# A change to a kernel

A Trainium2 kernel in raw Bass. Each change is traced through the code before it is run; then its result is given, and at the end why.

## The inputs

From the reference program:

~~~python
kernel_name = 'mk_prb_d1_jaxref_r8_8b0793'
~~~

The reference program's inputs, by name, type and shape:

~~~text
L0_attn_x: float32 [8, 512, 128]
L0_attn_Wq_down: float32 [128, 1024]
L0_attn_Wk_down: float32 [128, 1024]
L0_attn_Wv_down: float32 [128, 1024]
L0_attn_Wq_up_c: float32 [64, 4]
L0_attn_Wq_up_e: float32 [64, 4]
L0_attn_Wk_up_c: float32 [64, 4]
L0_attn_Wk_up_e: float32 [64, 4]
L0_attn_Wv_up: float32 [64, 8]
L0_attn_Wc: float32 [128, 128]
L0_ffn_Wqkv: float32 [6, 128, 3072]
L0_ffn_q_scale: float32 [6, 64]
L0_ffn_k_scale: float32 [6, 64]
L0_ffn_Wo: float32 [6, 1024, 128]
L0_ffn_ln_g: float32 [6, 128]
L0_ffn_ln_b: float32 [6, 128]
L0_ffn_W1: float32 [6, 128, 682]
L0_ffn_b1: float32 [6, 682]
L0_ffn_W2: float32 [6, 341, 128]
L0_ffn_b2: float32 [6, 128]
~~~

## The kernel

This version passes the check below. Parts that the changes do not touch are left out, as marked.

~~~python
import math
from contextlib import ExitStack
import numpy as np
import concourse.bass as bass
from concourse import mybir
F32, F32R, BF16 = mybir.dt.float32, mybir.dt.float32r, mybir.dt.bfloat16
ACT = mybir.ActivationFunctionType
ALU = mybir.AluOpType
AX = mybir.AxisListType
P = 128
B, T, C = 8, 512, 128
TT = T // P
NTOK = B * T
HEADS, DA, LAT = 16, 8, 64
DEPTH, D, WIN = 6, 64, 32
HP = HEADS // 2
# ... lines 17 to 19 left out
MASKED = -1.0e30
# ... lines 21 to 23 left out
def shape_constants():
# ... lines 25 to 31 left out
    power = ((t - T // 2) / (WIN // 2)).astype(f32)
# ... lines 33 to 50 left out
    row, key = np.arange(P), np.arange(2 * WIN)
    q = row % WIN
    ok = (key[None] >= q[:, None]) & (key[None] <= q[:, None] + WIN)
    first = ok & (key[None] >= WIN)
    lmask = np.stack([np.tile(np.where(np.concatenate([m, ok], 1), 0.0, MASKED), (1, HP // 2)) for m in (first, ok)], 1)
    tri = np.where(np.arange(P)[None] <= np.arange(P)[:, None], 0.0, MASKED)
    bf = mybir.dt.np(BF16)
    return {
        "c_rot": rot, "c_crot": crot, "c_lmask": lmask.astype(bf), "c_tri": tri.astype(bf),
# ... lines 60 to 66 left out
def build(nc, ins, out, layers=DEPTH):
    ctx = ExitStack()
    with ctx:
# ... lines 70 to 81 left out
        identb = sb("identb", [P], BF16)
        lmask = sb("lmask", [2, HP * 2 * WIN], BF16)
# ... lines 84 to 88 left out
        wo_bd = sb("wo_bd", [HP, 2, C])
        wvo = sb("wvo", [HEADS, C])
# ... lines 91 to 97 left out
        xs = sb("xs", [WIN + T])
        xwin = sb("xwin", [TT, 2, 4, P], F32R)
        p2 = sb("p2", [2, HP, 2, 2 * WIN], F32R)
        ptT = sb("ptT", [2, HP, P], F32R)
        ssq, lnb, rn = sb("ssq", [2, 2, 16]), sb("lnb", [2, 2, 16]), sb("rn", [2, 2, 16])
        smax, ssum, srec = sb("smax", [2, HP]), sb("ssum", [2, HP]), sb("srec", [2, HP])
# ... lines 104 to 113 left out
        ysb = take(2, 8, HEADS * WIN)
        sqb, t12 = take(4, 512), take(2, 2, 512)
        qn = take(4, 512)
        dd, pT = take(2, 512), take(2, 512)
        xw = take(TT, 2, C)
        qbd = take(2, HP, 4, 2, WIN)
        kT = take(HP, WIN + T)
# ... lines 121 to 123 left out
        wqk_raw, wv_raw = take(2 * INNER), take(HP, C)
# ... lines 125 to 130 left out
        assert at[0] <= AREA - 4096 - HP * (WIN + T)
# ... lines 132 to 146 left out
        wd = area[:, NTOK:NTOK + 3 * HP * P].rearrange("p (a b c) -> p a b c", a=3, b=HP)
        xtok = area[:, 0:NTOK].rearrange("p (n c) -> p n c", c=C)
        lx = xn_all.rearrange("p (b t) -> p b t", t=T)
        final = area[:, AREA - 2 * NTOK:AREA].rearrange("p (s b t c) -> p s b t c", s=2, b=B, t=TT)
        lnm, lnv, lnr = sb("lnm", [NTOK // P]), sb("lnv", [NTOK // P]), sb("lnr", [NTOK // P])
        mlp = p2[:, :, :, :, :].rearrange("p a b c d -> p (a b c d)").rearrange("p (s e t) -> p s e t", s=2, e=2)
        mlp_hi, mlp_lo = mlp[:, 0], mlp[:, 1]
        split_qk = mlp
        stacks = xwin[:, :, :, :, :].rearrange("p a b c d -> p (a b c d)").rearrange("p (s g t) -> p s g t", s=2, g=4)
        qm = xwin[:, :, :, :, :].rearrange("p a b c d -> p (a b c d)").rearrange("p (n x t) -> p n x t", n=4, x=2)
        stack_q = wqk_hi[:, :].rearrange("p (g t) -> p g t", g=4)
        stack_k = wqk_lo[:, :].rearrange("p (g t) -> p g t", g=4)
        mrows = ptT[:, :, 0:2, :]
        xs_hi, xs_lo = xwin[:, :, 0, 0, :], xwin[:, :, 1, 0, :]
        chunks = [stacks[:, i // 4, i % 4, :] for i in range(8)]
        chunks += [ptT[:, i // 2, 4 * (i % 2):4 * (i % 2) + 4, :].rearrange("p a b -> p (a b)") for i in range(4)]
        uu_hi = [chunks[0:3], chunks[3:6]]
        uu_lo = [chunks[6:9], chunks[9:12]]
# ... lines 165 to 171 stand in the diff
            "ln0_mean", "ln0_sq", "ln0_rstd", "ln0_x", "xn_tr", "xT_ready", "xs_zero",
            "rows_set", "rows_out0", "rows_out1", "qk_out", "mx_out", "v32_zero", "v32_set", "nmx_zero", "c_proj", "c_half", "c_rope", "c_split",
            "stack_q0", "stack_q1", "stack_q2", "stack_q3", "stack_k0", "stack_k1", "stack_k2", "stack_k3", "qm_ready", "v_mm", "v_half",
            "rows_read", "rows_read_act", "c_s1", "c_mt", "c_mh", "mrow0", "mrow1", "mrow2", "mrow3",
            "c_s2", "c_exp", "c_sel", "c_pv", "c_perm", "c_inv", "c_yraw", "yT_ready", "ca_mm", "res_in", "ca_out",
            "kT_zero", "w_split", "w_split_h", "w_split_a", "rots_ready", "wvo_mm", "wvo_ready", "xs_part", "xs_lower", "xs_high", "xs_ready",
            "proj", "sq", "rotd", "ssq", "ssq_raw", "guard_set", "ln_part", "rn", "add", "qn", "tr", "ev", "score",
            "smax", "sub", "masked", "exp", "ssum", "srec", "pn", "pt", "ptev", "yy", "yev",
            "xwt", "xwev", "oo", "xupd",
            "lx", "lx_zero", "lmean", "ldif", "lsq", "lvar", "lln", "lrs", "xn", "bias", "b1_ready", "mhi", "mlo", "gate", "gelu", "aa",
            "uu", "uh", "ul", "w2_split", "down", "mx",
            "f_in", "f_tr", "f_sum", "f_out",
        )}
        block = ctx.enter_context(nc.Block())
# ... lines 186 to 193 left out
        def behind(t, i, part, lag):
            s = t - lag
            if (part == 0 and s < 0) or (part == 2 and s >= 2 * TT):
                return None
            return s % TT, i + s // TT
# ... lines 199 to 224 left out
        def rows_banks(*op):
            first = 2 * (turn[op] % 2)
            return banks[:, first:first + 2, :]
# ... lines 228 to 231 left out
        def _(sp):
# ... lines 233 to 235 left out
            for dst, name in ((ident, "c_id"), (identb, "c_idb"), (tri, "c_tri"), (krows, "c_rows"), (perm, "c_perm"), (avg, "c_avg")):
                sp.dma_start(dst[:, :], ins[name]).then_inc(S["const"], 16)
            sp.dma_start(lmask[:, :, :], ins["c_lmask"]).then_inc(S["const"], 16)
# ... lines 239 to 318 left out
        def _(pe):
            def mm(o, a, b, start=True, stop=True):
                return nc.tensor.matmul(o, a, b, start=start, stop=stop, skip_group_check=True)
            def split3(o, a_hi, a_lo, b_hi, b_lo):
                mm(o, a_hi, b_hi, True, False)
                mm(o, a_hi, b_lo, False, False)
                return mm(o, a_lo, b_hi, False, True)
            pe.wait_ge(S["const"], 9 * 16)
            for b in range(B):
                if b == 4:
                    pe.wait_ge(S["c_weights"], 8 * 16)
                    for i, (up, n) in enumerate(((upq, 16), (upk, 16), (upv, 8))):
                        for hp in range(HP):
                            m = mm(ps[4 + i][:, hp * 2 * n:(hp + 1) * 2 * n], wd[:, i, hp, :],
# ... lines 333 to 337 left out
                for t in range(TT):
                    m = nc.tensor.transpose(ps[b % 4][:, t * P:(t + 1) * P], xtok[:, b * TT + t, :], ident[:, :])
# ... lines 340 to 347 left out
            def project_causal(a, side):
                o = free_banks("rope", a, side)
                for i in range(2):
                    mm(o[:, i, :], wcomb[:, 2 * side + i, :], xT[:, a * T:(a + 1) * T]).then_inc(S["c_proj"], 1)
            def causal_values(a):
                o = free_banks("v", a)
                for t in range(TT):
                    m = mm(o[:, 0, t * P:(t + 1) * P], xT[:, a * T + t * P:a * T + (t + 1) * P], wcomb[:, 4, :])
# ... lines 356 to 360 left out
            def move_sums(a, j):
                o = free_banks("perm", a, j)
                pe.wait_ge(S["c_yraw"], 2 * a + j + 1)
                mm(o[:, 0, :], perm, yraw).then_inc(S["c_perm"], 1)
            def causal_out(a):
                o = free_banks("out", a)
                pe.wait_ge(S["yT_ready"], 2 * a + 2)
                for t in range(TT):
                    mm(o[:, 0, t * P:(t + 1) * P], yT[:, 0, t * P:(t + 1) * P], wc[:, 0, :], True, False)
                    m = mm(o[:, 0, t * P:(t + 1) * P], yT[:, 1, t * P:(t + 1) * P], wc[:, 1, :], False, True)
                m.then_inc(S["ca_mm"], 1)
            def rows_of_scores(n, u):
# ... lines 373 to 377 left out
                keys, queries = (qt + 1) * P, slice(qt * P, (qt + 1) * P)
                low, high = slice(0, 64), slice(64, P)
                for g, rows in ((0, low), (1, high)):
                    mm(o[:, g, 0:keys], qm[rows, n % 4, x, queries], stack_k[rows, hg, 0:keys], True, False)
                for g, rows in ((0, low), (1, high)):
                    mm(o[:, g, queries], identb[rows, :], tri[rows, :], False, False)
                for g, rows in ((0, low), (1, high)):
                    mm(o[:, g, queries], identb2[rows, :], tri2[rows, :], False, True).then_inc(S["c_s1"], 1)
            def columns_of_scores(n, p):
# ... lines 387 to 390 left out
                o = ps[4 + 2 * p % 3], ps[4 + (2 * p + 1) % 3]
                low, high = slice(0, 64), slice(64, P)
                blocks = (((0, 0),), ((1, 0),), ((2, 0), (3, 2 * P)))[T_]
                for kt, c0 in blocks:
                    for g, rows in ((0, low), (1, high)):
                        m = mm(o[g][:, c0:c0 + T - kt * P], stack_k[rows, hg, kt * P:(kt + 1) * P], qm[rows, n % 4, x, kt * P:T],
                               c0 == 0, True)
                        if kt == blocks[-1][0]:
                            m.then_inc(S["c_s2"], 1)
            def weigh_causal(n):
# ... lines 401 to 405 left out
                for kt in range(TT):
                    pe.wait_ge(S["c_sel"], 4 * n + kt + 1)
                    e, c0 = ((et0, 0), (et1, 0), (et2, 0), (et2, 2 * P))[kt]
                    for r in range(4):
                        m = mm(ps[7][32 * r:32 * r + 32, kt * P:T], v32[:, a % 2, (kt * 4 + r) * 2 + hg // 2, hg % 2, :],
                               e[:, n % 2, r, c0:c0 + T - kt * P], hg % 2 == 0 and kt == 0, hg % 2 == 1 and kt == 3)
# ... lines 412 to 451 left out
            with pe.Fori(0, layers) as l:
                def mean(b):
# ... lines 454 to 456 left out
                    mm(ps[b % 4][:, :], avg[:, :], lx[:, b, :]).then_inc(S["lmean"], 1)
                def variance(b):
# ... lines 459 to 461 left out
                    mm(ps[4 + b % 4][:, :], avg[:, :], lx[:, b, :]).then_inc(S["lvar"], 1)
                pe.wait_ge(S["gelu"], l * (3 * B))
                def step(t, i, part):
                    def g_of(bt):
                        return l * B + bt
                    def join_weights():
# ... lines 468 to 474 left out
                        for j in range(2):
                            hp = 2 * t + j
                            m = mm(mbank[:, j * 256:(j + 1) * 256], wv_raw[:, hp, :],
                                   wo_bd[:, hp, :, :].rearrange("p a b -> p (a b)"))
                        m.then_inc(S["wvo_mm"], 1)
                    def project(c):
                        if not (v := behind(t, i, part, 0)):
                            return
                        tt, bt = v
                        if c == 0:
                            pe.wait_ge(S["xs_ready"], g_of(bt) * 4 + tt + 1)
                        if part == 0 and t == 0:
                            pe.wait_ge(S["w_split"], 8 * l + 2 * c + 2)
                        g = g_of(bt) * 16 + (4 * tt + c)
                        pe.wait_ge(S["sq"], g)
                        pe.wait_ge(S["rotd"], g)
                        w = slice(c * 512, (c + 1) * 512)
                        split3(pj[c % 2][:, :], xs_hi[:, tt, :], xs_lo[:, tt, :], wqk_hi[:, w], wqk_lo[:, w])\
                            .then_inc(S["proj"], 1)
                    def turn_qk(c):
                        if not (v := behind(t, i, part, 1)):
                            return
                        tt, bt = v
                        g = g_of(bt) * 16 + (4 * tt + c)
                        pe.wait_ge(S["qn"], g + 7)
                        if c == 3:
# ... lines 501 to 527 stand in the diff
                            return
                        tt, bt = v
# ... lines 530 to 537 stand in the diff
                        if not (v := behind(t, i, part, lag)):
                            return
                        tt, bt = v
                        m_ = g_of(bt) * 8 + 2 * tt + wp
                        pe.wait_ge(S["ptev"], m_ + 1)
                        pe.wait_ge(S["xwev"], g_of(bt) * 4 + tt + 1)
                        pe.wait_ge(S["yev"], m_)
                        for part_ in range(2):
                            cols = slice(256 * part_, 256 * part_ + 256)
                            for w2_ in range(2):
                                keys = slice(64 * w2_, 64 * w2_ + 64)
                                m = mm(ybank[w2_][:, cols], xw[keys, tt, wp, :], pT[keys, wp, cols])
                                if part_:
                                    m.then_inc(S["yy"], 1)
                    def windows():
                        if not (v := behind(t, i, part, 1)):
                            return
                        tt, bt = v
                        g = g_of(bt) * 4 + tt
                        pe.wait_ge(S["ev"], g * 4 + 3)
                        for wp in range(2):
                            m = nc.tensor.transpose(rbank[:, wp * P:(wp + 1) * P], xs[:, tt * P + wp * WIN:(tt + 1) * P + wp * WIN],
                                                    ident[:, :])
                        m.then_inc(S["xwt"], 1)
                    def project_out(wp):
                        for lag, k in OUT_PARTS[wp]:
                            v = behind(t, i, part, lag)
                            if not v or v[0] % 2 == 0:
                                continue
                            tt, bt = v
                            hf = tt // 2
                            if k == 0:
# ... lines 570 to 576 stand in the diff
                    if part == 2 and t == LAG + 2 * TT - 1:
                        pe.wait_ge(S["rotd"], (l + 1) * (16 * B) + 1)
                        pe.wait_ge(S["sq"], (l + 1) * (16 * B) + 1)
                        pe.wait_ge(S["ev"], (l + 1) * (16 * B))
                        pe.wait_ge(S["masked"], (l + 1) * (8 * B))
                        for b in range(4):
                            mean(b)
# ... lines 584 to 595 stand in the diff
                pipeline(pe, step)
                for b in range(4):
                    if b == 3:
                        pe.wait_ge(S["xupd"], (l + 1) * (2 * B))
                    variance(b)
                    mean(b + 4)
                for b in range(4, B):
                    variance(b)
                pe.wait_ge(S["ldif"], (l + 1) * B)
                pe.wait_ge(S["w1_loaded"], (l + 1) * 16)
                pe.wait_ge(S["w_loaded2"], (l + 1) * (9 * 16))
                for c, (f0, fn) in enumerate(FCH):
                    for j, f in ((c, f0), (3 + c, FF + f0)):
                        m = mm(ps[3][0:fn, j:j + 1], w1[:, f:f + fn], lng[:, 1:2])
                m.then_inc(S["bias"], 1)
                def down(n, e):
                    pe.wait_ge(S["ul"], n * 3 + 3)
                    pe.wait_ge(S["mx"], n - 1 if e else n)
                    for c, (f0, fn) in enumerate(FCH):
                        mm(ps[6 + e][:, :], w2_hi[0:fn, c, :], uu_hi[e][c][0:fn], c == 0, False)
                        mm(ps[6 + e][:, :], w2_hi[0:fn, c, :], uu_lo[e][c][0:fn], False, False)
                        m = mm(ps[6 + e][:, :], w2_lo[0:fn, c, :], uu_hi[e][c][0:fn], False, c == 2)
                    m.then_inc(S["down"], 1)
                def mlp_pair(n0, first):
                    for e in range(2):
                        n = n0 + e
                        pe.wait_ge(S["mlo"], n + 1)
                        for c, (f0, fn) in enumerate(FCH):
                            pe.wait_ge(S["gelu"], (n - 1) * 3 + c + 1 if not first or e else n * 3)
                            f = slice(FF + f0, FF + f0 + fn)
                            split3(ps[c][0:fn, :], w1_hi[:, f], w1_lo[:, f], mlp_hi[:, e, :], mlp_lo[:, e, :])\
                                .then_inc(S["gate"], 1)
                        pe.wait_ge(S["uu"], n * 3)
                        for c, (f0, fn) in enumerate(FCH):
                            if first and e == 0:
# ... lines 631 to 634 left out
                            f = slice(f0, f0 + fn)
                            split3(ps[3 + c][0:fn, :], w1_hi[:, f], w1_lo[:, f], mlp_hi[:, e, :], mlp_lo[:, e, :])\
                                .then_inc(S["aa"], 1)
                        if e and first:
                            pe.wait_ge(S["lln"], (l + 1) * B)
                            pe.wait_ge(S["w2_split"], 2 * l + 2)
                        if e or not first:
# ... lines 642 to 649 left out
            for b in range(B):
                pe.wait_ge(S["mx"], (layers - 1) * B + (b + 1 if b < 6 else B))
                for t in range(TT):
                    c0 = b * T + t * P
                    m = nc.tensor.transpose(ps[b][:, t * P:(t + 1) * P], xT[:, c0:c0 + P], ident[:, :])
                m.then_inc(S["f_tr"], 1)
        @block.scalar
        def _(act):
            def copy(o, i):
                return nc.scalar.activation(o, i, ACT.Copy)
            nc.scalar.preload_act_table_set("natural_log_exp_and_others")
            act.wait_ge(S["eps_set"], 1)
            def turned_tokens(b):
                act.wait_ge(S["xn_tr"], b + 1)
                copy(xT[:, b * T:(b + 1) * T], ps[b % 4][:, :]).then_inc(S["xT_ready"], 1)
            for q in range(4):
# ... lines 666 to 671 left out
                tiles = slice(8 * q, 8 * q + 8)
# ... lines 673 to 682 left out
            for i in range(2):
                act.wait_ge(S["wcomb_mm"], i + 1)
                src = ps[4 + i][:, 0:256].rearrange("p (h s d) -> p h s d", h=HEADS, s=2)
                for s in range(2):
                    copy(wcomb[:, 2 * i + s, :].rearrange("p (h d) -> p h d", h=HEADS), src[:, :, s, :])\
                        .then_inc(S["wcomb_ready"], 1)
            act.wait_ge(S["wcomb_mm"], 3)
            copy(wcomb[:, 4, :].rearrange("p (r g d) -> p g r d", r=4, g=4),
                 ps[6][:, 0:128].rearrange("p (g r d) -> p g r d", g=4, r=4)).then_inc(S["wcomb_ready"], 1)
            for side in range(2):
                copy(split_qk[:, side, 0, :], krows[:, side:side + 1].to_broadcast([P, T])).then_inc(S["rows_set"], 1)
            def exp_pair(n, p):
# ... lines 695 to 699 left out
                for g in range(2):
                    act.wait_ge(S["c_s2"], 12 * n + 2 * p + g + 1)
                    nc.scalar.activation((et0, et1, et2)[T_][:, n % 2, 2 * g + x, :], ps[4 + (2 * p + g) % 3][:, 0:w], ACT.Exp)\
                        .then_inc(S["c_exp"], 1)
            def heads_of_max(n):
# ... lines 705 to 707 left out
                copy(mrows[0:32, n % 2, 0, :], rows_banks("max", n)[0:32, 0, 0:P]).then_inc(S["c_mh"], 1)
            def weighed_causal(a, j):
                act.wait_ge(S["c_pv"], 4 * (4 * a + 2 * j + 2))
                need(act, "yT_ready", 2 * a + j)
                copy(yraw, ps[7][:, :]).then_inc(S["c_yraw"], 1)
# ... lines 713 to 718 left out
            def heads_of_turned(a, side):
# ... lines 720 to 722 left out
                copy(split_qk[:, side, 0, :], ra[:, side, :]).then_inc(S["c_split"], 1)
            def values_out(a):
# ... lines 725 to 728 left out
                copy(v32[:, a % 2, :, 0, 0:DA], cols[:, :, 0, :]).then_inc(S["v_half"], 1)
                act.wait_ge(S["v_half"], a + 1)
                copy(v32[:, a % 2, :, 1, 2 * DA:3 * DA], cols[:, :, 1, :]).then_inc(S["rows_read_act"], 1)
# ... lines 732 to 753 left out
            def heads_of_weights(l):
                act.wait_ge(S["w_loaded"], (l + 1) * (5 * 16))
                for c in range(4):
                    w = slice(c * 512, (c + 1) * 512)
                    copy(wqk_hi[:, w], wqk_raw[:, w]).then_inc(S["w_split_h"], 1)
# ... lines 759 to 761 left out
            with act.Fori(0, layers) as l:
                def heads_of_tokens(tt, bt):
                    g = (l * B + bt) * 4 + tt
                    act.wait_ge(S["xs_part"], g + 1)
                    c0 = WIN + tt * P
                    copy(xs_hi[:, tt, :], xs[:, c0:c0 + P]).then_inc(S["xs_high"], 1)
# ... lines 768 to 771 left out
                def step(t, i, part):
                    def g_of(bt):
                        return l * B + bt
                    def joined_weights():
# ... lines 776 to 778 left out
                        copy(wvo[:, 4 * t:4 * t + 4, :], mbank[:, :].rearrange("p (a b) -> p a b", a=4))\
                            .then_inc(S["wvo_ready"], 1)
                    def square(c):
                        if not (v := behind(t, i, part, 0)):
                            return
                        tt, bt = v
                        g = g_of(bt) * 16 + (4 * tt + c)
                        act.wait_ge(S["proj"], g + 1)
                        act.wait_ge(S["ssq_raw"], g + 1 - c % 2)
                        nc.scalar.activation(sqb[:, c, :], pj[c % 2][:, :], ACT.Square).then_inc(S["sq"], 1)
                    def norms(lag, half):
                        if not (v := behind(t, i, part, lag)):
                            return
                        tt, bt = v
                        n = (g_of(bt) * 4 + tt) * 2 + half
# ... lines 794 to 800 left out
                        act.wait_ge(S["qn"], (g_of(bt) * 16 + 4 * tt + 2 * half))
                        nc.scalar.activation(rn[:, tt % 2, half, :], lnb[:, tt % 2, half, :], ACT.Exp, scale=-0.5)\
                            .then_inc(S["rn"], 1)
                    def turned_qk(c):
                        if not (v := behind(t, i, part, 1)):
                            return
                        tt, bt = v
                        act.wait_ge(S["tr"], g_of(bt) * 16 + (4 * tt + c) + 4)
                        if part == 0 and t == 1:
                            act.wait_ge(S["kT_zero"], 1)
                        if c == 0:
                            act.wait_ge(S["score"], (g_of(bt) * 4 + tt) * 2)
                        src = rbank[:, :].rearrange("p (j w q) -> p j w q", j=4, w=4)
                        if c < 2:
                            for h2 in range(2):
                                r = slice(64 * h2, 64 * h2 + 64)
                                m = copy(qbd[r, tt % 2, 4 * c:4 * c + 4, :, h2, :], src[r])
                        else:
                            m = copy(kT[:, 4 * (c - 2):4 * (c - 2) + 4, WIN + tt * P:WIN + (tt + 1) * P],
                                     rbank[:, :].rearrange("p (j q) -> p j q", j=4))
                        m.then_inc(S["ev"], 1)
                    def exp(lag, wp):
                        if not (v := behind(t, i, part, lag)):
                            return
                        tt, bt = v
                        act.wait_ge(S["sub"], g_of(bt) * 8 + 2 * tt + wp + 1)
                        nc.scalar.activation(dd[:, wp, :], dd[:, wp, :], ACT.Exp).then_inc(S["exp"], 1)
                    def mask_ahead(lag, wp):
                        if not (v := behind(t, i, part, lag)):
                            return
# ... lines 831 to 837 stand in the diff
                        tt, bt = v
# ... lines 839 to 845 stand in the diff
                        tt, bt = v
                        m_ = g_of(bt) * 8 + 2 * tt + wp
                        act.wait_ge(S["yy"], m_ * 2 + 4)
                        act.wait_ge(S["oo"], g_of(bt) * 2 + tt // 2)
                        pairs_of_windows = ysb[:, tt // 2, 4 * (tt % 2):4 * (tt % 2) + 4, :].rearrange("p (a b) n -> p b a n", b=2)
                        copy(pairs_of_windows[:, wp, :, :], banks[:, 5:7, :]).then_inc(S["yev"], 1)
                    def windows():
                        if not (v := behind(t, i, part, 1)):
                            return
                        tt, bt = v
                        g = g_of(bt) * 4 + tt
                        act.wait_ge(S["xwt"], g + 1)
                        if not (part == 0 and t - 1 < TT):
                            act.wait_ge(S["yy"], g * 4 - 10)
                        copy(xw[:, tt, :, :], rbank[:, 0:256].rearrange("p (w c) -> p w c", w=2)).then_inc(S["xwev"], 1)
                    for wp in range(2):
# ... lines 862 to 873 stand in the diff
                        turned_qk(2 * wp + 1)
                    joined_weights()
                    if part == 2 and t == LAG + 2 * TT - 1:
                        for b in range(4):
                            square_tokens(b)
                heads_of_tokens(0, 0)
                heads_of_tokens(1, 0)
                pipeline(act, step)
                def inverse_deviation(b):
                    act.wait_ge(S["lvar"], l * B + b + 1)
                    nc.scalar.activation(lrs[:, b, :], ps[4 + b % 4][:, :], ACT.Ln, bias=eps[:, :]).then_inc(S["lln"], 1)
                    act.wait_ge(S["lln"], l * B + b + 1)
                    nc.scalar.activation(lrs[:, b, :], lrs[:, b, :], ACT.Exp, scale=-0.5).then_inc(S["lrs"], 1)
                for b in range(4):
                    inverse_deviation(b)
                    square_tokens(b + 4)
                    if b == 1:
                        act.wait_ge(S["w1_loaded"], (l + 1) * 16)
                        act.wait_ge(S["mx"], l * B)
                        copy(w1_hi[:, :], w1).then_inc(S["w_split_a"], 1)
# ... lines 894 to 897 left out
                for c, (f0, fn) in enumerate(FCH):
                    m = copy(w2_hi[0:fn, c, :], w2[0:fn, c, :])
# ... lines 900 to 902 left out
                def heads_of_values(n, e, first=False):
                    for c, (f0, fn) in enumerate(FCH):
                        act.wait_ge(S["uu"], n * 3 + c + 1)
                        if c == 0 and not first:
                            act.wait_ge(S["down"], n - 1)
                        copy(uu_hi[e][c][0:fn], uu[0:fn, e, c, :]).then_inc(S["uh"], 1)
                def gates(n, e):
                    for c, (f0, fn) in enumerate(FCH):
# ... lines 911 to 913 left out
                        nc.scalar.activation(gg[0:fn, e, c, :], ps[c][0:fn, :], ACT.Gelu,
                                             bias=b1[0:fn, 3 + c:4 + c]).then_inc(S["gelu"], 1)
                for e in range(2):
                    if e:
                        heads_of_values(l * B, 0, first=True)
                    act.wait_ge(S["xn"], l * B + 3 * e + 3)
                    for c, (f0, fn) in enumerate(FCH):
                        act.wait_ge(S["gate"], (l * B + e) * 3 + c + 1)
                        nc.scalar.activation(gg[0:fn, e, c, :], ps[c][0:fn, :], ACT.Gelu,
# ... lines 923 to 931 left out
        def _(dve):
            tt_, ts_ = nc.vector.tensor_tensor, nc.vector.tensor_scalar
            def bc(v, shape, axis):
                return v.unsqueeze(axis).to_broadcast(shape)
# ... lines 936 to 939 left out
            for name, n in (("sq", 1), ("rotd", 1), ("ssq_raw", 3), ("add", 1), ("tr", 3), ("score", 2), ("yy", 2),
# ... lines 941 to 950 left out
            for q in range(4):
                tiles = slice(8 * q, 8 * q + 8)
                dve.wait_ge(S[f"xload{q}"], 16)
                nc.vector.tensor_reduce(lnm[:, tiles], xtok[:, tiles, :], AX.X, ALU.add).then_inc(S["ln0_mean"], 1)
# ... lines 955 to 964 left out
            def rope(a, side):
# ... lines 966 to 968 left out
                tt_(ra[:, side, :], o[:, 0, :], crot[:, 2 * side, :], ALU.mult).then_inc(S["c_half"], 1)
                dve.wait_ge(S["c_proj"], a * 4 + 2 * side + 2)
                dve.wait_ge(S["c_half"], a * 2 + side + 1)
                tt_(rb_[:, side, :], o[:, 1, :], crot[:, 2 * side + 1, :], ALU.mult).then_inc(S["rows_read"], 1)
            def maxima(n, u):
# ... lines 974 to 977 left out
                nc.vector.tensor_reduce(nmx[:, n % 2, 0:16].rearrange("p (g x t) -> p g x t", g=2, t=TT)[:, :, x, qt],
                                        rows_banks("unit", n, u)[:, :, 0:(qt + 1) * P], AX.X, ALU.max, negate=True)\
                    .then_inc(S["rows_read"], 1)
            def rests_of_max(n):
                dve.wait_ge(S["c_mh"], n + 1)
                tt_(mrows[0:32, n % 2, 1, :], rows_banks("max", n)[0:32, 0, 0:P], mrows[0:32, n % 2, 0, :].bitcast(F32), ALU.subtract)\
                    .then_inc(S["rows_read"], 1)
            def causal_sum(a):
                dve.wait_ge(S["ca_mm"], a + 1)
                dve.wait_ge(S["res_in"], (a + 1) * 16)
                tt_(xres[:, 1, :, :], rows_banks("out", a)[:, 0, :].rearrange("p (t c) -> p t c", t=TT), xres[:, 0, :, :], ALU.add)\
# ... lines 989 to 1011 left out
            nc.vector.memset(xs[:, 0:WIN + 1], 0.0).then_inc(S["xs_zero"], 1)
            def prepare_weights(l):
                dve.wait_ge(S["w_loaded"], (l + 1) * (5 * 16))
                for c in range(4):
                    w = slice(c * 512, (c + 1) * 512)
                    dve.wait_ge(S["w_split_h"], 4 * l + c + 1)
                    tt_(wqk_lo[:, w], wqk_raw[:, w], wqk_hi[:, w].bitcast(F32), ALU.subtract).then_inc(S["w_split"], 2)
                for s in range(2):
                    for u in range(2):
                        m = tt_(rots[:, :, s, u, :], rot[:, :, s, u, :], bc(qks[:, s, u, :], [P, TT, D], 1), ALU.mult)
# ... lines 1022 to 1024 left out
            with dve.Fori(0, layers) as l:
                def deviation(b):
                    dve.wait_ge(S["lmean"], l * B + b + 1)
                    dve.wait_ge(S["lx"], l * B + b + 1)
                    tt_(ld[:, b, :], lx[:, b, :], ps[b % 4][:, :], ALU.subtract).then_inc(S["ldif"], 1)
# ... lines 1030 to 1032 left out
                def step(t, i, part):
                    def g_of(bt):
                        return l * B + bt
                    def rotate(c):
                        if not (v := behind(t, i, part, 0)):
                            return
                        tt, bt = v
                        g = g_of(bt) * 16 + (4 * tt + c)
# ... lines 1041 to 1043 left out
                        src = bc(pj[c % 2][:, :].rearrange("p (h d) -> p h d", h=8), [P, 2, 8, D], 1)
                        tt_(t12[:, c % 2, :, :].rearrange("p u (h d) -> p u h d", h=8), src,
                            bc(rots[:, tt, s, :, :], [P, 2, 8, D], 2), ALU.mult).then_inc(S["rotd"], 1)
                    def square_sums(half):
                        if not (v := behind(t, i, part, 0)):
                            return
                        tt, bt = v
                        g = g_of(bt) * 16 + (4 * tt + 2 * half)
                        dve.wait_ge(S["sq"], g + 3)
                        dve.wait_ge(S["ln_part"], g_of(bt) * 8 + 2 * tt + half)
                        nc.vector.tensor_reduce(ssq[:, tt % 2, half, :], sqb[:, 2 * half:2 * half + 2, :].rearrange("p c (h d) -> p (c h) d", h=8), AX.X, ALU.add)\
                            .then_inc(S["ssq_raw"], 2)
                    def shift(wp):
                        if not (v := behind(t, i, part, 2)):
                            return
# ... lines 1059 to 1070 stand in the diff
                        tt, bt = v
                        m_ = g_of(bt) * 8 + 2 * tt + wp
                        dve.wait_ge(S["exp"], m_ + 1)
                        d3 = dd[:, wp, :].rearrange("p (h k) -> p h k", h=HP)
                        nc.vector.tensor_reduce(ssum[:, wp, :], d3, AX.X, ALU.add).then_inc(S["ssum"], 1)
                        dve.wait_ge(S["ssum"], m_ + 1)
                        nc.vector.reciprocal(srec[:, wp, :], ssum[:, wp, :]).then_inc(S["srec"], 1)
                    def shift_early():
                        if part == 2 and t == LAG + 2 * TT - 2:
                            dve.wait_ge(S["oo"], (l + 1) * (2 * B))
                            dve.wait_ge(S["xupd"], (l + 1) * (2 * B) - 2)
                            nc.vector.memset(lx[64:128, :, 0:1], 0.0).then_inc(S["lx_zero"], 1)
                            dve.wait_ge(S["lx_zero"], l + 1)
                            for b in range(B - 1):
                                shift_tokens(b)
                    def update():
                        v = behind(t, i, part, LAG)
# ... lines 1088 to 1090 left out
                        hf = tt // 2
                        dve.wait_ge(S["oo"], g_of(bt) * 2 + hf + 2)
                        dst = xT[:, bass.ds(bt * T + hf * 256, 256)]
                        tt_(dst, mbank[:, 0:256], dst, ALU.add).then_inc(S["xupd"], 1)
                    if part == 2 and t == LAG + 2 * TT - 1:
                        dve.wait_ge(S["pt"], (l + 1) * (8 * B) + 2)
                        dve.wait_ge(S["tr"], (l + 1) * (16 * B) + 3)
                        dve.wait_ge(S["xwev"], (l + 1) * (4 * B))
# ... lines 1099 to 1115 left out
                def first_split(e):
# ... lines 1117 to 1120 left out
                    tt_(mlp_lo[:, e, :], src, mlp_hi[:, e, :].bitcast(F32), ALU.subtract).then_inc(S["mlo"], 1)
# ... lines 1122 to 1125 left out
                for b in range(B):
                    if b + 5 < B:
                        deviation(b + 5)
                    if b == 2:
                        dve.wait_ge(S["w_split_a"], 2 * l + 1)
                        tt_(w1_lo[:, :], w1, w1_hi[:, :].bitcast(F32), ALU.subtract).then_inc(S["w_split_a"], 1)
# ... lines 1132 to 1135 left out
                    if b == 5:
                        dve.wait_ge(S["bias"], l + 1)
                        added = ps[3][:, 0:6].rearrange("p (s c) -> p s c", s=2)
                        biases = b1[:, :].rearrange("p (s c) -> p s c", s=2)
                        last = FCH[2][1]
                        tt_(biases[:, :, 0:2], added[:, :, 0:2], biases[:, :, 0:2], ALU.add).then_inc(S["b1_ready"], 1)
                        tt_(biases[0:last, :, 2], added[0:last, :, 2], biases[0:last, :, 2], ALU.add).then_inc(S["b1_ready"], 1)
                dve.wait_ge(S["w2_split"], 2 * l + 1)
                for c, (f0, fn) in enumerate(FCH):
                    m = tt_(w2_lo[0:fn, c, :], w2[0:fn, c, :], w2_hi[0:fn, c, :].bitcast(F32), ALU.subtract)
                m.then_inc(S["w2_split"], 1)
                def split_tokens(n, first, e):
                    dve.wait_ge(S["aa"], (n - 1) * 3)
                    src = xn_all[:, bass.ds(first * T, T)]
                    nc.vector.tensor_copy(mlp_hi[:, e, :], src).then_inc(S["mhi"], 1)
                    dve.wait_ge(S["mhi"], n + 1)
                    tt_(mlp_lo[:, e, :], src, mlp_hi[:, e, :].bitcast(F32), ALU.subtract).then_inc(S["mlo"], 1)
                def gated(n, e, c):
# ... lines 1154 to 1156 left out
                    nc.vector.scalar_tensor_tensor(uu[0:fn, e, c, :], ps[3 + c][0:fn, :], b1[0:fn, c:c + 1],
                                                   gg[0:fn, e, c, :], ALU.add, ALU.mult).then_inc(S["uu"], 1)
                def add_result(n, batch, e):
                    dve.wait_ge(S["down"], n + 1)
                    dst = xT[:, bass.ds(batch * T, T)]
                    nc.vector.scalar_tensor_tensor(dst, ps[6 + e][:, :], lng[:, 2:3], dst, ALU.add, ALU.add)\
# ... lines 1163 to 1180 left out
            for b in range(B):
                dve.wait_ge(S["f_tr"], b + 1)
                tt_(final[:, 1, b, :, :], ps[b][:, :].rearrange("p (t c) -> p t c", t=TT), final[:, 0, b, :, :], ALU.add)\
                    .then_inc(S["f_sum"], 1)
        @block.gpsimd
        def _(pool):
# ... lines 1187 to 1198 left out
            def causal_part(n, kt):
                pool.wait_ge(S["c_exp"], 12 * n + (4, 8, 12, 12)[kt])
                e, c0 = ((et0, 0), (et1, 0), (et2, 0), (et2, 2 * P))[kt]
                diagonal = e[:, n % 2, :, c0:c0 + P]
# ... lines 1203 to 1208 left out
            def rests_of_turned(a, side):
                pool.wait_ge(S["c_split"], 4 * a + 2 * side + 1)
                nc.gpsimd.tensor_tensor(split_qk[:, side, 1, :], ra[:, side, :], split_qk[:, side, 0, :].bitcast(F32), ALU.subtract)\
# ... lines 1212 to 1240 left out
            nc.gpsimd.memset(qbd.rearrange("p a b c d e -> p (a b c d e)"), 0.0)
            nc.gpsimd.memset(kT[:, :, 0:WIN], 0.0).then_inc(S["kT_zero"], 1)
            pool.wait_ge(S["xs_zero"], 1)
            with pool.Fori(0, layers) as l:
                def load_tile(tt, bt, again):
# ... lines 1246 to 1249 left out
                    c0, base = WIN + tt * P, bt * T + tt * P
                    late = 1 if tt == 0 else 0
                    lower, upper = xs[0:64, c0:c0 + P], xs[64:128, c0 + late:c0 + P]
                    x_lower, x_upper = xT[0:64, bass.ds(base, P)], xT[64:128, bass.ds(base - 1 + late, P - late)]
                    pt_(lower, x_lower, xs[0:64, 0:1].to_broadcast([64, P]), ALU.subtract).then_inc(S["xs_lower"], 1)
                    pool.wait_ge(S["xs_lower"], g + 1)
                    pt_(upper, x_upper, xs[64:128, 0:1].to_broadcast([64, P - late]), ALU.subtract).then_inc(S["xs_part"], 1)
                    pool.wait_ge(S["xs_part"], g + 1)
                def rests_of_tile(tt, bt):
                    g = (l * B + bt) * 4 + tt
                    c0 = WIN + tt * P
                    pool.wait_ge(S["xs_high"], g + 1)
                    pt_(xs_lo[:, tt, :], xs[:, c0:c0 + P], xs_hi[:, tt, :].bitcast(F32), ALU.subtract)\
                        .then_inc(S["xs_ready"], 1)
                def step(t, i, part):
                    def g_of(bt):
                        return l * B + bt
                    def load_next():
                        if v := behind(t, i, part, -2):
                            tt, bt = v
                            pool.wait_ge(S["add"], (g_of(bt) * 4 + tt) * 4 - 4)
                            load_tile(*v, not (part == 0 and t + 2 < TT))
                    def add(c):
                        if not (v := behind(t, i, part, 0)):
                            return
                        tt, bt = v
                        g = g_of(bt) * 16 + (4 * tt + c)
# ... lines 1277 to 1282 left out
                    def scale(lag, c):
                        if not (v := behind(t, i, part, lag)):
                            return
                        tt, bt = v
                        g = g_of(bt) * 16 + (4 * tt + c)
                        half = c // 2
                        pool.wait_ge(S["rn"], g_of(bt) * 8 + (2 * tt + half + 1))
# ... lines 1290 to 1293 left out
                    def normalise(lag, wp):
                        if not (v := behind(t, i, part, lag)):
                            return
                        tt, bt = v
                        m_ = g_of(bt) * 8 + 2 * tt + wp
                        pool.wait_ge(S["srec"], m_ + 1)
                        pt_(dd[:, wp, :].rearrange("p (h k) -> p h k", h=HP),
                            dd[:, wp, :].rearrange("p (h k) -> p h k", h=HP),
                            srec[:, wp, :].unsqueeze(2).to_broadcast([P, HP, 64]), ALU.mult).then_inc(S["pn"], 1)
                    for wp in range(2):
# ... lines 1304 to 1310 left out
                        if wp == 0 and not (part == 0 and t == 0) and (v := behind(t, i, part, -1)):
# ... lines 1312 to 1320 left out
                with pool.Fori(0, B // 2) as j:
                    for e in range(2):
                        n = l * B + 2 * j + e
                        for c, (f0, fn) in enumerate(FCH):
                            pool.wait_ge(S["uh"], n * 3 + c + 1)
                            pt_(uu_lo[e][c][0:fn], uu[0:fn, e, c, :], uu_hi[e][c][0:fn].bitcast(F32), ALU.subtract)\
                                .then_inc(S["ul"], 1)
def kernel(L0_attn_x, L0_attn_Wq_down, L0_attn_Wk_down, L0_attn_Wv_down, L0_attn_Wq_up_c, L0_attn_Wq_up_e,
# ... lines 1329 to 1333 left out
    def turned(w):
        return np.asarray(w).T.reshape(HP, P, C).transpose(1, 0, 2)
# ... lines 1336 to 1344 left out
    Wo = np.asarray(L0_ffn_Wo).reshape(DEPTH, HP, 2, D, C).transpose(0, 2, 3, 1, 4)
    WvT = W[:, :, 2 * INNER:].transpose(0, 2, 1).reshape(DEPTH, HP, P, C).transpose(0, 2, 1, 3)
# ... lines 1347 to 1368 left out
~~~

## The check

Each version is built for the chip and then run in the instruction-level simulator with its race detector on. The run must end, and the outputs must be finite and agree with the reference within bounds. A version can fail by a data race, a semaphore race, a deadlock, NaN or inf, wrong values, a read of memory that it has not written, or a refusal by the build. The simulator fills memory that was never written with NaN and refuses most reads of bytes that still belong to an earlier tile.

## Change 1, to the kernel above

~~~diff
--- before.py
+++ after.py
@@ -165,7 +165,8 @@
         spare = sb("spare", [28])
         banks = ctx.enter_context(nc.psum_tensor("bank", [P, 8, 512], F32))
         ps = [banks[:, i, :] for i in range(8)]
-        pj, rbank, sbank, tbank, ybank, mbank = ps[0:2], ps[2], ps[3], ps[4], ps[5:7], ps[7]
+        pj, rbank, ybank, mbank = ps[0:2], ps[2], ps[5:7], ps[7]
+        sbanks = banks[:, 3:5, 0:256]
         S = {n: sem(n) for n in (
             "const", "xload0", "xload1", "xload2", "xload3", "c_weights", "eps_set", "wo_zero", "w_loaded", "w_loaded2", "w1_loaded", "w2_loaded",
             "wcomb_mm", "wcomb_ready",
@@ -501,27 +502,37 @@
                             pe.wait_ge(S["xwev"], g_of(bt) * 4 + tt + 1)
                         else:
                             pe.wait_ge(S["ev"], g)
+                        if c % 2 == 1 and (w := behind(t, i, part, 3)):
+                            pe.wait_ge(S["ptev"], g_of(w[1]) * 8 + 2 * w[0] + c // 2 + 1)
                         for j in range(4):
                             m = nc.tensor.transpose(rbank[:, j * P:(j + 1) * P], qn[:, c, j * P:(j + 1) * P],
                                                     ident[:, :])
                         m.then_inc(S["tr"], 1)
-                    def score(wp):
+                    def masked_and_turned(wp):
                         if not (v := behind(t, i, part, 2)):
                             return
                         tt, bt = v
                         pe.wait_ge(S["ev"], g_of(bt) * 16 + 4 * tt + 4)
                         if part == 0 and t == 2 and wp == 0:
                             pe.wait_ge(S["sub"], g_of(bt) * 8)
-                            mm(sbank[:, :], identb[:, :], lmask[:, 0, :], True, False)
+                            pe.wait_ge(S["ptev"], g_of(bt) * 8)
+                            for h2 in range(2):
+                                mm(sbanks[:, h2, :], identb[:, :], lmask[:, 0, 256 * h2:256 * h2 + 256], True, False)
                         else:
                             pe.wait_ge(S["masked"], g_of(bt) * 8 + 2 * tt + wp)
-                        for g in range(HP):
-                            for x in range(2):
-                                hp, w = 2 * (g // 2) + x, wp + 2 * (g % 2)
-                                k0 = tt * P + w * WIN
-                                m = mm(sbank[64 * x:64 * x + 64, g * 64:(g + 1) * 64],
-                                       qbd[:, tt % 2, hp, w, :, :].rearrange("p a b -> p (a b)"),
-                                       kT[:, hp, k0:k0 + 2 * WIN], False, x == 1 and g == HP - 1)
+                    def score(wp):
+                        if not (v := behind(t, i, part, 2)):
+                            return
+                        tt, bt = v
+                        for i_ in range(2):
+                            for w in range(2):
+                                k0, c0 = tt * P + (wp + 2 * w) * WIN, (2 * i_ + w) * 64
+                                for j in range(4):
+                                    for h2 in range(2):
+                                        rows, hp = slice(64 * h2, 64 * h2 + 64), 4 * i_ + j
+                                        m = mm(sbanks[WIN * j:WIN * j + WIN, h2, c0:c0 + 64],
+                                               qbd[rows, tt % 2, hp, wp + 2 * w, h2, :], kT[rows, hp, k0:k0 + 2 * WIN],
+                                               False, i_ == 1 and w == 1)
                         m.then_inc(S["score"], 1)
                     def turn_p(wp):
                         if not (v := behind(t, i, part, 3)):
@@ -530,8 +541,13 @@
                         m_ = g_of(bt) * 8 + 2 * tt + wp
                         pe.wait_ge(S["pn"], m_ + 2)
                         pe.wait_ge(S["ptev"], m_)
+                        if v := behind(t, i, part, 1):
+                            if wp == 0:
+                                pe.wait_ge(S["ev"], g_of(v[1]) * 16 + 4 * v[0] + 1)
+                            else:
+                                pe.wait_ge(S["xwev"], g_of(v[1]) * 4 + v[0] + 1)
                         for j in range(4):
-                            m = nc.tensor.transpose(tbank[:, j * P:(j + 1) * P], dd[:, wp, j * P:(j + 1) * P],
+                            m = nc.tensor.transpose(rbank[:, j * P:(j + 1) * P], dd[:, wp, j * P:(j + 1) * P],
                                                     ident[:, :])
                         m.then_inc(S["pt"], 1)
                     def weigh(lag, wp):
@@ -570,7 +586,7 @@
                                 pe.wait_ge(S["yev"], g_of(bt) * 8 + 2 * tt + 2)
                                 pe.wait_ge(S["xupd"], g_of(bt) * 2 + hf)
                             for h in range(4 * k, 4 * k + 4):
-                                m = mm(mbank[:, 0:256], wvo[:, h, :], ysb[:, hf, :, h * WIN:(h + 1) * WIN],
+                                m = mm(mbank[:, 0:256], wvo[:, 2 * (h % HP) + h // HP, :], ysb[:, hf, :, h * WIN:(h + 1) * WIN],
                                        h == 0, h == HEADS - 1)
                             if k == 3:
                                 m.then_inc(S["oo"], 1)
@@ -584,12 +600,17 @@
                     for wp in range(2):
                         turn_qk(2 * wp)
                         project(2 * wp)
-                        project(2 * wp + 1)
                         if wp == 1:
                             windows()
+                        weighing = behind(t, i, part, 4 - wp)
+                        if not weighing:
+                            masked_and_turned(wp)
+                        project(2 * wp + 1)
+                        turn_p(wp)
+                        if weighing:
+                            masked_and_turned(wp)
+                        weigh(4 - wp, 1 - wp)
                         score(wp)
-                        turn_p(wp)
-                        weigh(4 - wp, 1 - wp)
                         turn_qk(2 * wp + 1)
                         project_out(wp)
                     join_weights()
@@ -831,7 +852,7 @@
                         tt, bt = v
                         act.wait_ge(S["sub"], g_of(bt) * 8 + 2 * tt + wp + 1)
                         first = tt == TT - 1 and wp == 1
-                        copy(sbank[:, :], lmask[:, 0 if first else 1, :]).then_inc(S["masked"], 1)
+                        copy(sbanks, lmask[:, 0 if first else 1, :].rearrange("p (b n) -> p b n", b=2)).then_inc(S["masked"], 1)
                     def turned_p(wp):
                         if not (v := behind(t, i, part, 3)):
                             return
@@ -839,7 +860,7 @@
                         m_ = g_of(bt) * 8 + 2 * tt + wp
                         act.wait_ge(S["pt"], m_ + 3)
                         act.wait_ge(S["yy"], m_ * 2)
-                        copy(pT[:, wp, :], tbank[:, :]).then_inc(S["ptev"], 1)
+                        copy(pT[:, wp, :], rbank[:, :]).then_inc(S["ptev"], 1)
                     def weighed(lag, wp):
                         if not (v := behind(t, i, part, lag)):
                             return
@@ -862,12 +883,12 @@
                         mask_ahead(3 - wp, 1 - wp)
                         turned_qk(2 * wp)
                         square(2 * wp)
+                        if wp == 1:
+                            windows()
                         square(2 * wp + 1)
                         exp(3 - wp, 1 - wp)
+                        turned_p(wp)
                         norms(1 - wp, 1 - wp)
-                        if wp == 1:
-                            windows()
-                        turned_p(wp)
                         weighed(4 - wp, 1 - wp)
                         if wp == 0 and not (part == 0 and t == 0) and (v := behind(t, i, part, -1)):
                             heads_of_tokens(*v)
@@ -1059,12 +1080,12 @@
                         tt, bt = v
                         m_ = g_of(bt) * 8 + 2 * tt + wp
                         dve.wait_ge(S["score"], m_ + 3)
-                        s3 = sbank[:, :].rearrange("p (h k) -> p h k", h=HP)
-                        nc.vector.tensor_reduce(smax[:, wp, :], s3, AX.X, ALU.max).then_inc(S["smax"], 1)
+                        s3 = sbanks.rearrange("p b (h k) -> p b h k", h=4)
+                        nc.vector.tensor_reduce(smax[:, wp, :].rearrange("p (b h) -> p b h", b=2), s3, AX.X, ALU.max).then_inc(S["smax"], 1)
                         dve.wait_ge(S["smax"], m_ + 1)
                         dve.wait_ge(S["pt"], m_ + 1)
-                        tt_(dd[:, wp, :].rearrange("p (h k) -> p h k", h=HP), s3,
-                            bc(smax[:, wp, :], [P, HP, 64], 2), ALU.subtract).then_inc(S["sub"], 1)
+                        tt_(dd[:, wp, :].rearrange("p (b h k) -> p b h k", b=2, h=4), s3,
+                            bc(smax[:, wp, :].rearrange("p (b h) -> p b h", b=2), [P, 2, 4, 64], 3), ALU.subtract).then_inc(S["sub"], 1)
                     def sums(lag, wp):
                         if not (v := behind(t, i, part, lag)):
                             return
~~~

### Trace

1. The hunks in order.
   - Names: `tbank` (bank 4) goes. `sbanks = banks[:, 3:5, 0:256]` replaces `sbank` (bank 3).
   - PE `turn_qk`: odd c gains a `ptev` wait for the lag 3 tile.
   - PE score: split into `masked_and_turned` (waits, mask matmuls) and `score` (K=64, M=32 matmuls into banks 3 and 4).
   - PE `turn_p`: writes `rbank` (bank 2), with new `ev`/`xwev` waits taken only if `behind(t, i, part, 1)` holds.
   - PE `project_out`: `wvo` index becomes `2 * (h % HP) + h // HP`.
   - PE step order: `windows`, `masked_and_turned`, `turn_p`, `weigh`, `score` move.
   - ACT: `mask_ahead` writes `sbanks`; `turned_p` reads `rbank`; `windows` and `turned_p` move.
   - DVE `shift`: `sbanks` is read as [P, 2, 4, 64].

2. Score geometry. `qbd[rows, tt % 2, hp, w, h2, :]` has 64 rows and 32 columns. The output is partitions 32j..32j+31 of bank 3+h2, columns c0..c0+63. Do two row tiles meet in one bank? h2=0 uses rows 0..63 and bank 3; h2=1 uses rows 64..127 and bank 4. The Trainium skill's PSUM page warns about two row tiles in the same bank; each row tile keeps its own bank here, so this closes.

3. Accumulation bits. The first `masked_and_turned` of a layer issues a start=True matmul for each h2 over columns 0:256, all 128 partitions. That sets the bits of both banks over every column that `score` uses. Later masks are ACT copies, which leave the bits alone, and `score` uses start False, so it adds onto the mask. Values close.

4. Head order. The flat dd column is h2*256 + i*128 + w*64 + key, at partition 32j+q. A transposed 128-column chunk is numbered 2*h2+i, has rows 64w+key and columns 32j+q. `weigh` takes `cols` 256*part_, so ysb head index h = 8*h2 + 4*i + j = 8*h2 + hp. The true head is 2*hp+h2, which equals `2 * (h % HP) + h // HP`. The keys of w start at (wp+2w)*32, matching `xw` rows 64w.. of the transposed window. The mask rows use `row % WIN` and the columns alternate m, ok, matching w inside each i. This closes.

5. Mask and score ordering. `masked` needs `sub` of the previous unit, and `sub` is the last DVE read of both banks. `shift` waits `score` at m_+3 (two pre-increments, named in the printed list), hence the actual score. At a layer's start both mask matmuls write after `sub` and `ptev` reach g*8. The MLP's earlier reads of banks 3 and 4 raise `uu`, which feeds `uh`, `ul` and `down`, on which the PE waited. This closes.

6. `rbank` in a middle trip, PE order: qk0 (lag 1), turn_p(0) (lag 3), qk1, qk2, windows, turn_p(1), qk3, then qk0 of the next step. ACT reads in the order turned_qk(0), turned_p(0), turned_qk(1), turned_qk(2), windows, turned_p(1), turned_qk(3): the same order. The waits are:
   - turn_p(0): `ev` ≥ 16G+4tt+1, which covers qk0.
   - qk1: `ptev` ≥ 8G+2tt+1 of the lag 3 tile.
   - qk2: `ev` ≥ g, which covers qk1.
   - windows: `ev` ≥ 4*tile+3, which covers qk2.
   - turn_p(1): `xwev` of that tile.
   - qk3: `ptev` ≥ 8G+2tt+2.
   - next qk0: `ev` ≥ g, which covers qk3.
   
   The middle trip closes.

7. `rbank` in the tail, TT=4, part 2. Step t=8 has lag 1 tile s=7, the last one, so qk3 of s=7 is written near the end of the step and ACT reads it by `turned_qk(3)`. At t=9, `behind(9, i, 2, 1)` gives s=8 ≥ 2*TT, so None. Thus `turn_p(0)` of s=6 skips the `ev` wait. What else protects it? Its waits are `pn` ≥ m_+2 and `ptev` ≥ m_. `masked_and_turned(0)` does wait `ev` ≥ 16G+4tt+4 for s=7, which would cover qk3. Its position depends on `weighing = behind(9, i, 2, 4)`, s=5, valid. It is therefore called after `turn_p(0)`, and its wait comes too late.

8. Does `ptev` ≥ m_ imply the read of qk3? m_ belongs to s=6, wp=0, so count m_ ends with turned_p(1) of s=5, done at ACT step 8, wp=1. In that step `turned_p(wp)` stands before `turned_qk(2 * wp + 1)`. It does not imply it.

9. Does `pn` imply it? The last unit of a layer has m_+2 = (l+1)*8*B+1, one above the number of normalisations, so `pn` carries at least one pre-increment and the wait proves at most normalise(m_). That needs `exp` of s=6, wp=0, which ACT does as `exp(3 - wp, 1 - wp)` with wp=1 at step 8, again before `turned_qk(3)`. The following DVE sums and pool normalise could be held by another wait in unprinted order. Yet a DVE wait on `score` of s=7 there would deadlock, since score(0) is issued after turn_p(0), and no printed DVE or pool wait in this chain names `ev`. No path appears.

10. PE waits between the two: after qk3 at t=8 comes `project_out(1)`. Its printed waits are `yev` and `xupd` of earlier tiles. `yev` of an odd tile with lag 4 or more comes from ACT work ahead of turned_qk(3) of step 8. `turn_qk`, `project` and `windows` at t=9 return at once. `turn_p(0)` at t=9 can therefore overwrite all 512 columns of bank 2 while ACT still reads them for `kT`. The Trainium skill's PSUM page says a TensorE write with a ScalarE read on one bank and quadrant collides.

11. Remaining places. At t=10, turn_p(0) follows turn_p(1) of t=9, covered by `ptev` ≥ m_. `mean(2)` writes bank 2 at the last step; `lx` depends on `oo`, which depends on `weigh`, which waited for the last `ptev`. The `sbanks` copies and the reduce have 256-column runs in each bank and legal engines. No wait cycle appears: in the steady state the new waits of turn_p need only the earlier ACT reads of step 6.

12. Weighing: geometry, mask, head order and steady-state handoffs hold. The one fault is the drain step t=2*TT+1, where the conditional `ev` wait vanishes while the substitute wait sits after `turn_p(0)`. It is present in every layer. Unprinted order on pool or DVE could still hide it, but the printed lines order nothing. The expected result is a race report on PSUM bank 2, between the PE transpose of dd and ACT's copy into kT.

Verdict before the run: it fails with a data race (chance of passing: 17 in 100).

### Result

The version failed with a data race.

~~~text
PsumBankConflict: PSUM bank conflict (core 0): Activation READ(bank) and the earlier PE WRITE(bank) both use PSUM bank 2, partitions 0-31, and nothing orders them: the earlier instruction is PE instruction #6446 and engine Activation is only synchronized with PE instructions through #6438.
Prior Instruction I-6610 :  PE Matmult out=[dt.float32@bank_set+1408:[[4096, 128], [1, 128]]] in=[dt.float32@sb_ident_set:[[128, 128], [1, 128]], dt.float32@sb_area_set+14720:[[25856, 128], [1, 128]]] start_tensor_calc=True stop_tensor_calc=True is_transpose=True tile_size=(128, 128) tile_position=(0, 0)  update:S[s_pt]++1
Current Instruction I-9853 : ACT Activation wait:S[s_tr]>=R[Activation_tmp_9850] out=[dt.float32@sb_area_set+24096:[[25856, 128], [544, 4], [1, 128]]] in=[dt.float32@bank_set+1024:[[4096, 128], [1, 512]], 0, 1, 0] func=ActivationFunctionType.Copy  update:S[s_ev]++1
~~~

## Trying a fix

Steps 7 to 10 found this. The ACT read waiting on `s_tr` and writing +24096 with stride 544 is `turned_qk(3)` into `kT`; PE #6446, updating `s_pt`, is `turn_p`, past #6438. The repair must supply the vanished `ev` wait before that transpose.

~~~diff
--- before.py
+++ after.py
@@ -547,4 +547,6 @@
                             else:
                                 pe.wait_ge(S["xwev"], g_of(v[1]) * 4 + v[0] + 1)
+                        elif v := behind(t, i, part, 2):
+                            pe.wait_ge(S["ev"], g_of(v[1]) * 16 + 4 * v[0] + 4)
                         for j in range(4):
                             m = nc.tensor.transpose(rbank[:, j * P:(j + 1) * P], dd[:, wp, j * P:(j + 1) * P],
~~~

Only at t = 9 of part 2 is lag 1 absent while lag 2 is valid, so `turn_p` now waits for the fourth `ev` of the last tile, the count that `turned_qk(3)` supplies. ACT reaches that copy in step 8 without needing PE work of step 9, so no cycle appears. Later tail steps rest on `ptev`. The remaining risk is a second conflict on bank 3 or 4 that this report hid. Chance of passing: 86 in 100.

The patched version passed the check.

The passing run confirms the fault and the patch; the patched version was not run on a chip. The patch cures the fault: at t = 9 the transpose into bank 2 now follows ACT's last copy out of it. The branch also runs for wp = 1, where it repeats a wait already met. It gives up only the overlap of `turn_p(0)` with that copy; the shared bank stays. No other printed place needs the same mend.

## Why change 1 failed

The rule is the message's own, and the Trainium skill's PSUM page agrees: a TensorE write and a ScalarE read in one bank and quadrant need an order between them, or they collide as a hardware error. Before change 1 the two transposes had separate banks, `rbank` and `tbank`. A chip could meet the same collision, and `kT` could receive overwritten values (not run).

The trace in hindsight. Steps 7 and 8 decided it and hold: the dropped wait at t = 9 and the `ptev` count that stops short of `turned_qk(3)`.

Step 5 is unsupported in "`down`, on which the PE waited": the printed PE waits in the MLP include `uu`, `ul` and `mx` but not `down`, which PE itself increments.

Step 9 inferred the `pn` pre-increment from the count, since no printed line shows it, and step 10 guessed the lags in `OUT_PARTS`. The message settles the doubt about a hidden order through Pool or DVE, and the pass of the patched version shows that the `ev` wait was the missing one.

To carry over. When a change makes two pipeline stages of different lag share one PSUM bank, and the wait is conditional on the younger stage being active, walk the drain steps where that stage has ended but its last read may still be pending.
